# A change to a kernel

A Trainium2 kernel in raw Bass. Each change is traced through the code before it is run; then its result is given, and at the end why.

## The inputs

The reference program's inputs, by name, type and shape:

~~~text
L0_attn_x: float32 [8, 512, 128]
L0_attn_Wq_amp: float32 [128, 128]
L0_attn_Wk_amp: float32 [128, 128]
L0_attn_Wq_phi: float32 [128, 128]
L0_attn_Wk_phi: float32 [128, 128]
L0_attn_Wv: float32 [128, 128]
L0_attn_Wo: float32 [128, 128]
L0_attn_score_log_scale: float32 [16]
L0_ffn_Wqkv: float32 [384, 128]
L0_ffn_bqkv: float32 [384]
L0_ffn_Wo: float32 [128, 128]
L0_ffn_bo: float32 [128]
L0_ffn_g1: float32 [128]
L0_ffn_be1: float32 [128]
L0_ffn_g2: float32 [128]
L0_ffn_be2: float32 [128]
L0_ffn_Wg: float32 [8, 128]
L0_ffn_W1: float32 [8, 128, 512]
L0_ffn_b1: float32 [8, 512]
L0_ffn_W2: float32 [8, 512, 128]
L0_ffn_b2: float32 [8, 128]
L1_attn_Wq: float32 [128, 128]
L1_attn_bq: float32 [128]
L1_attn_Wk: float32 [128, 128]
L1_attn_bk: float32 [128]
L1_attn_Wv: float32 [128, 128]
L1_attn_bv: float32 [128]
L1_attn_Wo: float32 [128, 128]
L1_attn_bo: float32 [128]
L1_ffn_gate_w: float32 [8, 128]
L1_ffn_w1: float32 [8, 128, 352]
L1_ffn_w2: float32 [8, 352, 128]
L1_ffn_w3: float32 [8, 128, 352]
~~~

## The kernel

This version passes the check below. Parts that the changes do not touch are left out, as marked.

~~~python
from contextlib import ExitStack
import numpy as np
import concourse.bass as bass
from concourse import mybir
F32 = mybir.dt.float32
BF16 = mybir.dt.bfloat16
F16 = mybir.dt.float16
I32 = mybir.dt.int32
U32 = mybir.dt.uint32
ALU = mybir.AluOpType
ACT = mybir.ActivationFunctionType
X_AXIS = mybir.AxisListType.X
P = 128
B, S, D = 8, 512, 128
T = B * S
NT = T // P
NH = 16
HD = D // NH
MH = 4
MD = D // MH
E = 8
DF = 512
HID = 352
QT = S // P
GH = 4
# ... lines 26 to 28 left out
POS = P // B
# ... lines 30 to 36 left out
STACK_T = (F16, BF16)
KR = 48
SCALE0 = 256.0
SHIFT = (2.0 ** -14, 1.0)
(W_QA, W_KA, W_QP, W_KP, W_V0, W_O0, W_MQ, W_MK, W_MV, W_MO, W_Q1, W_K1, W_V1, W_O1) = range(14)
C_MQ, C_MK, C_Q1, C_K1, C_LS, C_PIH, C_EPS = range(7)
R_MV, R_MO, R_G1, R_BE1, R_G2, R_BE2, R_V1, R_O1 = range(8)
# ... lines 44 to 46 left out
    def __init__(self, sem, per=1, by=1):
        self.sem, self.per, self.by = sem, per, by
    def after(self, unit, k=0):
        return (n_of(unit) * self.per + k + 1) * self.by
    def done(self, unit):
        return (n_of(unit) + 1) * self.per * self.by
# ... lines 53 to 55 left out
    def __init__(self, turn, phase, cycle=2):
        self.turn, self.phase, self.cycle = turn, phase, cycle
# ... lines 58 to 79 left out
    def past(self, k):
        return not isinstance(self.turn, int) or self.n >= k
def in_steps(eng, units, depth, step, cycle=2, first=4):
    turns = (units - first) // cycle
    for t in range(first):
        step(Unit(t // cycle, t % cycle, cycle))
    with eng.Fori(0, turns) as i:
        for phase in range(cycle):
            step(Unit(i + first // cycle, phase, cycle))
    for t in range(first + cycle * turns, units + depth - 1):
        step(Unit(t // cycle, t % cycle, cycle))
def active(t, k, units):
    return not isinstance(t.turn, int) or 0 <= t.n - k < units
def wide(row):
    return row.unsqueeze(1).broadcast_to([P, QT, D])
def phase_resources(nc, ctx, phase):
    def sb(name, shape, dtype=F32):
        return ctx.enter_context(nc.sbuf_tensor(f"{phase}_{name}", shape, dtype))
# ... lines 98 to 111 left out
    def signal(name, per=1, by=1):
        sem = ctx.enter_context(nc.semaphore(f"{phase}_{name}"))
        numbers.append(sem.num)
        return Signal(sem, per, by)
    return sb, banks, signal
def setup(nc, k):
    with ExitStack() as ctx:
        sb, banks, signal = phase_resources(nc, ctx, "setup")
# ... lines 120 to 137 left out
        def _(sp):
# ... lines 139 to 142 left out
            rows = [k.arg["L0_ffn_bqkv"][2 * D:3 * D], k.arg["L0_ffn_bo"], k.arg["L0_ffn_g1"], k.arg["L0_ffn_be1"], k.arg["L0_ffn_g2"],
# ... lines 144 to 166 left out
        def _(pool):
# ... lines 168 to 183 left out
            pool.tensor_copy(k.identb[:, :], k.ident[:, :]).then_inc(ident_ready.sem, 1)
# ... lines 185 to 195 left out
            for n, m in enumerate(range(-(B - 1), B)):
                pool.wait_ge(base_set.sem, 16 + n)
                pool.affine_select(out=k.batch_mask[:, :], in_=k.batch_mask[:, :], compare_op=ALU.not_equal,
                                   fill=0.0, base=-POS * m, pattern=[[-1, P]], channel_multiplier=1)\
# ... lines 200 to 206 left out
        def _(pe):
            pe.wait_ge(ident_ready.sem, 1)
            for n in range(14):
                pe.wait_ge(raw_in[n].sem, 16)
                pe.transpose(turned_ps[:, n // 4, n % 4 * D:(n % 4 + 1) * D], wraw[:, n, :], k.ident[:, :])\
# ... lines 212 to 214 left out
            pe.transpose(turned_ps[:, 3, 256:256 + E], graw[:, 0, :], k.ident[0:E, 0:E])
            pe.transpose(turned_ps[:, 3, 256 + E:256 + 2 * E], graw[:, 1, :], k.ident[0:E, 0:E])\
              .then_inc(turned.sem, 1)
        @block.vector
        def _(dve):
            dve.memset(k.col[:, C_LS:C_LS + 1], float(np.log(SCALE0))).then_inc(scale_ready.sem, 1)
            dve.wait_ge(scale_exp.sem, 1)
            dve.tensor_scalar(k.hscale[:, :], k.hscale[:, :], float(HD) ** -0.5 * SCALE0 ** -2, None, ALU.mult)\
               .then_inc(scale_ready.sem, 1)
            dve.wait_ge(scale_ready.sem, 2)
def ln_stats(dve, src, stats, mv, stats_done, mv_done, unit, src_ready=None):
    if src_ready:
        dve.wait_ge(src_ready.sem, src_ready.done(unit))
    for j in range(QT):
        dve.bn_stats(stats[:, j, 0:6], src[:, j, :]).then_inc(stats_done.sem, 1)
    dve.wait_ge(stats_done.sem, stats_done.done(unit))
    dve.tensor_copy(stats[:, 0, 6:7], stats[:, 0, 0:1])
    for j in range(QT):
        dve.bn_aggr(mv[:, j, :], stats[:, j, 0:6]).then_inc(mv_done.sem, 1)
def ln_rstd(pool, k, mv, var_eps, rstd, mv_done, eps_done, rstd_done, unit):
    pool.wait_ge(mv_done.sem, mv_done.done(unit))
    pool.tensor_tensor(var_eps[:, :], mv[:, :, 1], k.ln_eps[:, :], ALU.add).then_inc(eps_done.sem, 1)
    pool.wait_ge(eps_done.sem, eps_done.done(unit))
    pool.tensor_tensor(rstd[:, :], var_eps[:, :], k.half[:, :], ALU.pow).then_inc(rstd_done.sem, 1)
def ln_apply(dve, dst, src, mv, rstd, rstd_done, xn_done, unit):
    dve.wait_ge(rstd_done.sem, rstd_done.done(unit))
    for j in range(QT):
        dve.tensor_scalar(dst[:, j, :], src[:, j, :], mv[:, j, 0:1], rstd[:, j:j + 1], ALU.subtract, ALU.mult)\
           .then_inc(xn_done.sem, 1)
def mix0(nc, k):
    UNITS = T // (QT * P)
    with ExitStack() as ctx:
# ... lines 247 to 263 stand in the diff
        y = sb("y", [P, 2, QT, D])
        yT = sb("yT", [P, QT * P])
        stats_a, stats_c = sb("stats_a", [P, QT, 7]), sb("stats_c", [P, QT, 7])
# ... lines 267 to 334 stand in the diff
                    .then_inc(res_g_done.sem, 1)
# ... lines 336 to 408 stand in the diff
                    pe.wait_ge(pT_ready.sem, pT_ready.done(u + 2))
# ... lines 410 to 569 stand in the diff
        c, t = divmod(n, NT)
        src = k.y[:, t, :] if layer == 0 else k.scaled[:, c, t, :]
        done = k.scattered[layer][n % 4]
        if n >= 4:
            pool.wait_ge(done.sem, n // 4 * 16)
        pool.indirect_dma_start(dst, bass.IndirectOffsetOnAxis(ap=k.rank_row[:, n:n + 1], axis=0), src, None)\
            .then_inc(done.sem, 16)
def norm1(nc, k):
    with ExitStack() as ctx:
        sb, banks, signal = phase_resources(nc, ctx, "norm1")
        z_tile = sb("z_tile", [P, 4, QT, D])
        xn = sb("xn", [P, 2, QT, D])
        xnT = sb("xnT", [P, 2, QT * P])
        stats, mv = sb("stats", [P, QT, 7]), sb("mv", [P, 2, QT, 2])
        var_eps, rstd = sb("var_eps", [P, 2, QT]), sb("rstd", [P, 2, QT])
        ps = banks("ps", 4)
        z_in = [signal(f"z_in{i}", by=16) for i in range(4)]
        summed, sum_kept = signal("summed"), signal("sum_kept")
        stats_done, mv_done, eps_done, rstd_done = signal("stats_done", QT), signal("mv_done", QT), signal("eps_done"), signal("rstd_done")
        xn_done, xn_kept, turned, turned_ready = signal("xn_done", QT), signal("xn_kept"), signal("turned"), signal("turned_ready")
        logits_ps, logits_done = signal("logits_ps"), signal("logits_done")
        block = ctx.enter_context(nc.Block())
        def here(u):
            return bass.ds(u.n * QT, QT)
        @block.sync
        def _(sp):
            def step(t):
                if t.past(4):
                    sp.wait_ge(xn_done.sem, xn_done.done(t - 4))
                    sp.wait_ge(sum_kept.sem, sum_kept.done(t - 4))
                sp.dma_start(z_tile[:, t.phase, :, :], k.z[bass.ds(t.n, 1), :, :].rearrange("b (j p) d -> p (b j) d", p=P))\
                  .then_inc(z_in[t.phase].sem, 16)
            in_steps(sp, B, 1, step, 4)
        @block.vector
        def _(dve):
            def step(t):
                if active(t, 0, B):
                    x_tile = z_tile[:, t.phase, :, :]
                    dve.wait_ge(z_in[t.phase].sem, (t.turn + 1) * 16)
                    dve.tensor_tensor(x_tile, x_tile, k.x_sum[:, here(t), :], ALU.add).then_inc(summed.sem, 1)
                    ln_stats(dve, x_tile, stats, mv[:, t.par, :, :], stats_done, mv_done, t, summed)
                if active(t, 1, B):
# ... lines 612 to 615 left out
                    ln_apply(dve, xn[:, u.par, :, :], z_tile[:, u.phase, :, :], mv[:, u.par, :, :], rstd[:, u.par, :],
                             rstd_done, xn_done, u)
                if active(t, 2, B):
                    u = t - 2
                    dve.wait_ge(logits_ps.sem, logits_ps.done(u))
                    dve.tensor_copy(k.logits[:, here(u), :], ps[:, 2 + u.par, 0:QT * E].rearrange("p (j e) -> p j e", j=QT))\
                       .then_inc(logits_done.sem, 1)
# ... lines 623 to 625 left out
            def step(t):
                ln_rstd(pool, k, mv[:, t.par, :, :], var_eps[:, t.par, :], rstd[:, t.par, :], mv_done, eps_done, rstd_done, t)
            in_steps(pool, B, 1, step, 4)
        @block.scalar
        def _(act):
            def step(t):
                act.wait_ge(summed.sem, summed.done(t))
                act.copy(k.x_sum[:, here(t), :], z_tile[:, t.phase, :, :]).then_inc(sum_kept.sem, 1)
                act.wait_ge(xn_done.sem, xn_done.done(t))
                act.copy(k.y[:, here(t), :], xn[:, t.par, :, :]).then_inc(xn_kept.sem, 1)
                act.wait_ge(turned.sem, turned.done(t))
                if t.past(2):
                    act.wait_ge(logits_ps.sem, logits_ps.done(t - 2))
                act.copy(xnT[:, t.par, :], ps[:, t.par, :]).then_inc(turned_ready.sem, 1)
# ... lines 640 to 660 left out
def prepare(nc, k, layer):
    COMP = 2 - layer
# ... lines 663 to 665 left out
    SPLIT = 3 if layer == 0 else 1
    DEPTH = SPLIT + 1
    FIRST = 6 if layer == 0 else 4
    with ExitStack() as ctx:
        sb, banks, signal = phase_resources(nc, ctx, f"prepare{layer}")
        x_tile = sb("x_tile", [P, 2, QT, D]) if layer == 0 else None
        xn = sb("xn", [P, 2, QT, D])
        xnT = sb("xnT", [P, QT * P])
        stats, mv = sb("stats", [P, QT, 7]), sb("mv", [P, QT, 2])
        var_eps, rstd = sb("var_eps", [P, QT]), sb("rstd", [P, QT])
# ... lines 676 to 678 left out
        if layer == 0:
            turn = sb("turn", [P, 2, S])
# ... lines 681 to 685 left out
        ps = banks("prep_ps", 7)
        XV, AMP, PHI, MS = 0, 1, 3, 5
        x_in = [signal(f"x_in{i}", by=16) for i in range(2)]
        stats_done, mv_done, eps_done, rstd_done = signal("stats_done", QT), signal("mv_done", QT), signal("eps_done"), signal("rstd_done")
        xn_done = signal("xn_done", QT if layer == 0 else 1)
        x_turned, xT_ready = signal("x_turned"), signal("xT_ready")
        projected, v_proj, v_ready = signal("projected"), signal("v_proj"), signal("v_ready")
# ... lines 693 to 715 left out
            def step(t):
                if layer == 0 and active(t, 0, B):
                    load(t)
                if active(t, DEPTH, B):
                    store(t - DEPTH)
# ... lines 721 to 874 left out
            def normalise(u):
                dve.wait_ge(inv_done.sem, inv_done.done(u))
                if u.past(1):
                    dve.wait_ge(vals_done.sem, vals_done.done(u - 1))
                dve.tensor_tensor(amp_n[:, :, :], amp[:, u.par, :, :], inv[:, :, :], ALU.mult).then_inc(amp_n_done.sem, 1)
# ... lines 880 to 944 left out
def route(nc, k, layer):
    COPIES = layer + 1
    W = COPIES * NT
# ... lines 948 to 950 left out
        sb, banks, signal = phase_resources(nc, ctx, f"route{layer}")
# ... lines 952 to 959 left out
        keep = sb("keep", [P, E, W])
# ... lines 961 to 971 left out
        probs = sb("probs", [P, NT, E])
        denom = sb("denom", [P, NT])
        share = sb("share", [P, COPIES, NT])
        ps = banks("route_ps", 2)
# ... lines 976 to 1063 left out
def experts(nc, k, layer):
# ... lines 1065 to 1067 left out
    src, dst = ((k.sorted0, k.done0), (k.sorted1, k.done1))[layer]
    LOADS = 5
    RING = 4
    with ExitStack() as ctx:
        sb, banks, signal = phase_resources(nc, ctx, f"experts{layer}")
        rows = sb("rows", [P, RING, 2, D])
# ... lines 1074 to 1081 left out
        ps = banks("experts_ps", 8)
        TURN, OUT = 0, 7
# ... lines 1084 to 1089 left out
        DEPTH = 3
# ... lines 1091 to 1123 left out
            def step(t):
                if active(t, 0, TL):
                    load(t)
                if active(t, 5, TL):
                    store(t - 5)
# ... lines 1129 to 1223 left out
            def step(t):
                if active(t, 1, TL):
                    into_hidden(t - 1)
                if active(t, 0, TL):
                    turn(t)
                if active(t, 2, TL):
                    out_of_hidden(t - 2)
# ... lines 1231 to 1235 left out
def attend(nc, k, layer):
    UNITS = B * NG
    RING = 4
    HP = GH // 2
    KM = KR + 2
    MCH, SCH = 5, 5
    stacks = ((k.q_stack, k.k_stack), (k.q_stack1, k.k_stack1))[layer]
    w_o = (W_O0, W_O1)[layer]
    half_t, shift = STACK_T[layer], SHIFT[layer]
    ident_half = (k.identh, k.identb)[layer]
    with ExitStack() as ctx:
        sb, banks, signal = phase_resources(nc, ctx, f"attend{layer}")
# ... lines 1248 to 1250 left out
        neg_max = sb("neg_max", [P, 2, 2, HP, QT])
        max_parts = sb("max_parts", [P, 2, 2, 2, HP * QT], half_t)
        maxT = sb("maxT", [2 * GH * QT, 2, P], half_t)
        probs = sb("probs", [P, 2, 2 * SCH, S])
# ... lines 1255 to 1259 left out
        x_tile = sb("x_tile", [P, 2, QT, D]) if layer == 0 else None
        ps = banks("attend_ps", 8)
        MAXB, PROB, MIX, TURN = 0, 4, 6, 7
# ... lines 1263 to 1266 left out
        scored, maxed = signal("scored", 2 * MCH), signal("maxed", MCH)
# ... lines 1268 to 1270 left out
        prob_ps, exped, masked = signal("prob_ps", 2 * SCH), signal("exped", 2 * SCH), signal("masked", QT)
        mixed, mixT_ready, mix_turned, inv_done, context_done = (signal(x) for x in ("mixed", "mixT_ready", "mix_turned", "inv_done", "context_done"))
        context_turned, contextT_ready, projected, added = (signal(x) for x in ("context_turned", "contextT_ready", "projected", "added"))
        x_in = [signal(f"x_in{i}", by=16) for i in range(2)]
# ... lines 1275 to 1284 left out
        DEPTH = 6
# ... lines 1286 to 1638 left out
    k.arg, k.out = dict(zip(names, args)), out
# ... lines 1640 to 1642 left out
        def sb(name, shape, dtype=F32):
            return ctx.enter_context(nc.sbuf_tensor(name, shape, dtype))
        k.x_flat = k.arg["L0_attn_x"]
# ... lines 1646 to 1650 left out
        k.wT = sb("wT", [P, 14, D])
        k.gateT = sb("gateT", [P, 2, E])
        k.row = sb("row", [P, 8, D])
        k.col = sb("col", [P, 7])
        k.hscale = sb("hscale", [P, NH])
        k.ident, k.identb = sb("ident", [P, P]), sb("identb", [P, P], BF16)
        k.identh, k.stairs = sb("identh", [P, P], F16), sb("stairs", [P, 2 * P], BF16)
        k.batch_mask = sb("batch_mask", [P, P], BF16)
        k.before, k.ones, k.head_mean = sb("before", [P, P]), sb("ones", [P, P]), sb("head_mean", [P, P])
        k.half, k.ln_eps = sb("half", [P, QT]), sb("ln_eps", [P, QT])
        k.counted_i, k.counted = sb("counted_i", [P, 64], I32), sb("counted", [P, 64])
        k.logits = sb("logits", [P, NT, E])
# ... lines 1663 to 1669 left out
        for phase in phases or PHASES:
# ... lines 1671 to 1696 left out
~~~

## The check

Each version is built for the chip and then run in the instruction-level simulator with its race detector on. The run must end, and the outputs must be finite and agree with the reference within bounds. A version can fail by a data race, a semaphore race, a deadlock, NaN or inf, wrong values, a read of memory that it has not written, or a refusal by the build. The simulator fills memory that was never written with NaN and refuses most reads of bytes that still belong to an earlier tile.

## Change 1, to the kernel above

~~~diff
--- before.py
+++ after.py
@@ -247,17 +247,22 @@
         sb, banks, signal = phase_resources(nc, ctx, "mix0")
         zeros = sb("zeros", [P, ROWS * D // P])
         x_tile = sb("x_tile", [P, 2, QT, D])
-        xn = sb("xn", [P, 2, QT, D])
+        xn = sb("xn", [P, 4, QT, D])
         xnT = sb("xnT", [P, QT * P])
         qT = sb("qT", [P, 2, QT * P])
-        k_heads = sb("k_heads", [P, 2, QT, MH, P])
-        v = sb("v", [P, 2, QT, D])
-        probs = sb("probs", [P, 2, MH, P])
+        kT = sb("kT", [P, 2, QT * P])
+        v = sb("v", [P, 4, QT, D])
+        score = sb("score", [P, 2, QT, MH, B])
+        top = sb("top", [P, QT * MH])
+        sums = sb("sums", [P, QT * MH])
+        same = sb("same", [P, P])
+        probs = sb("probs", [P, QT, MH, P])
         probsT = sb("probsT", [P, 2, MH, P])
-        neg_max = sb("neg_max", [P, 2, MH])
-        sums = sb("sums", [P, 2, MH])
-        rsums = sb("rsums", [P, 2, MH])
         mixedT = sb("mixedT", [P, QT * P])
+        v_bias, v_bias_wide = sb("v_bias", [P, 1]), sb("v_bias_wide", [P, P])
+        bias_row, bias_left = sb("bias_row", [P, D]), sb("bias_left", [P, D])
+        bias_split = sb("bias_split", [P, 3, D], BF16)
+        bias_parts, ones_b = sb("bias_parts", [96, D], BF16), sb("ones_b", [96, P], BF16)
         res = sb("res", [P, 2, QT, D])
         res_n = sb("res_n", [P, QT, D])
         res_g = sb("res_g", [P, QT, D])
@@ -267,68 +272,71 @@
         mv_a, mv_c = sb("mv_a", [P, QT, 2]), sb("mv_c", [P, QT, 2])
         ve_a, ve_c = sb("ve_a", [P, QT]), sb("ve_c", [P, QT])
         rstd_a, rstd_c = sb("rstd_a", [P, QT]), sb("rstd_c", [P, QT])
+        shift_a, shift_c = sb("shift_a", [P, QT]), sb("shift_c", [P, QT])
         ps = banks("mix_ps", 8)
-        XV, Q, K_, SC, PT, MX, OUT = 0, 1, 2, 3, 5, 6, 7
+        XQ, KV, SC, PT, MO = 0, 1, 2, 6, 7
         x_in = [signal(f"x_in{i}", B, 16) for i in range(2)]
-        heads_zero = signal("heads_zero")
+        v_bias_in = signal("v_bias_in", by=16)
+        same_set, bias_set = signal("same_set"), signal("bias_set")
+        bias_wide, bias_ps, bias_step, bias_rows = signal("bias_wide"), signal("bias_ps"), signal("bias_step"), signal("bias_rows", 3)
         zero_set, zero_out = signal("zero_set"), signal("zero_out", by=16)
         stats_a_done, mv_a_done = signal("stats_a_done", QT), signal("mv_a_done", QT)
-        eps_a_done, rstd_a_done = signal("eps_a_done"), signal("rstd_a_done")
+        eps_a_done, rstd_a_done, shift_a_done = signal("eps_a_done"), signal("rstd_a_done"), signal("shift_a_done")
         xn_done = signal("xn_done", QT)
         x_turned, xT_ready = signal("x_turned"), signal("xT_ready")
         q_proj, k_proj, v_proj = signal("q_proj"), signal("k_proj"), signal("v_proj")
-        q_ready, v_ready = signal("q_ready"), signal("v_ready")
-        k_ready_act, k_ready_dve = signal("k_ready_act", 2), signal("k_ready_dve", 2)
-        scored, maxed = signal("scored", QT), signal("maxed", QT)
-        exped, sums_inv, normed = signal("exped", QT * MH), signal("sums_inv", QT), signal("normed", QT)
-        p_turned, pT_ready, mixed = signal("p_turned", QT), signal("pT_ready", QT), signal("mixed", QT)
-        mixT_ready, projected, res_done, res_bias = (signal(x) for x in ("mixT_ready", "projected", "res_done", "res_bias"))
+        q_ready, k_ready, v_ready = signal("q_ready"), signal("k_ready"), signal("v_ready")
+        scored, score_kept = signal("scored", QT), signal("score_kept", QT)
+        topped, lowered, exped, summed, sums_inv, normed = (signal(x) for x in ("topped", "lowered", "exped", "summed", "sums_inv", "normed"))
+        spread, p_turned, pT_ready, mixed = signal("spread", QT), signal("p_turned", QT), signal("pT_ready", QT), signal("mixed", QT)
+        mixT_ready, projected, res_done = (signal(x) for x in ("mixT_ready", "projected", "res_done"))
         stats_c_done, mv_c_done = signal("stats_c_done", QT), signal("mv_c_done", QT)
-        eps_c_done, rstd_c_done = signal("eps_c_done"), signal("rstd_c_done")
+        eps_c_done, rstd_c_done, shift_c_done = signal("eps_c_done"), signal("rstd_c_done"), signal("shift_c_done")
         res_n_done, res_g_done, y_ready = signal("res_n_done", QT), signal("res_g_done"), signal("y_ready")
         y_kept = [signal(f"y_kept{i}", 1, 16) for i in range(2)]
         y_turned, yT_ready, logits_ps, logits_done = (signal(x) for x in ("y_turned", "yT_ready", "logits_ps", "logits_done"))
-        DEPTH = 4
+        DEPTH = 6
+        steps = [Unit(t // 4, t % 4, 4) for t in range(UNITS + DEPTH - 1)]
         block = ctx.enter_context(nc.Block())
+        def columns(j):
+            return slice(j * P, (j + 1) * P)
         @block.sync
         def _(sp):
             def load(u):
                 if u.past(2):
                     sp.wait_ge(xn_done.sem, xn_done.done(u - 2))
                 for b in range(B):
-                    src = k.x_flat[b, bass.ds(u.n * (QT * POS), QT * POS), :]
+                    src = k.x_flat[b, u.n * (QT * POS):(u.n + 1) * (QT * POS), :]
                     sp.dma_start(x_tile[b * POS:(b + 1) * POS, u.par, :, :],
                                  src.rearrange("(j s) d -> s j d", j=QT)).then_inc(x_in[u.par].sem, 16)
             def keep(u):
                 sp.wait_ge(y_ready.sem, y_ready.done(u))
-                sp.dma_start(k.y[:, bass.ds(u.n * QT, QT), :], y[:, u.par, :, :]).then_inc(y_kept[u.par].sem, 16)
+                sp.dma_start(k.y[:, u.n * QT:(u.n + 1) * QT, :], y[:, u.par, :, :]).then_inc(y_kept[u.par].sem, 16)
             fills = [(dst, a, min(8, TILES[layer] - a)) for layer, dst in enumerate((k.sorted0, k.sorted1))
                      for a in range(0, TILES[layer], 8)]
             def fill(dst, a, m):
                 sp.dma_start(dst[a * ROWS:(a + m) * ROWS, :].rearrange("(a p r) d -> p a (r d)", a=m, p=P),
                              zeros[:, :].unsqueeze(1).broadcast_to([P, m, ROWS * D // P])).then_inc(zero_out.sem, 16)
-            def step(t):
+            for t in steps:
                 if active(t, 0, UNITS):
                     load(t)
-                if isinstance(t.turn, int) and 1 <= t.n < 4:
+                if t.n == 0:
+                    sp.dma_start(v_bias[:, :], k.arg["L0_ffn_bqkv"][2 * D:3 * D].rearrange("(d o) -> d o", o=1))\
+                      .then_inc(v_bias_in.sem, 16)
+                if 1 <= t.n < 4:
                     sp.wait_ge(zero_set.sem, 1)
                     for f in fills[t.n - 1::3]:
                         fill(*f)
-                if active(t, 3, UNITS):
-                    keep(t - 3)
-            in_steps(sp, UNITS, DEPTH, step)
+                if active(t, 5, UNITS):
+                    keep(t - 5)
             for i in range(2):
                 sp.wait_ge(y_kept[i].sem, 16 * UNITS // 2)
             sp.wait_ge(zero_out.sem, 16 * len(fills))
         @block.gpsimd
         def _(pool):
             pool.memset(zeros[:, :], 0.0).then_inc(zero_set.sem, 1)
-            for half in range(2):
-                pool.memset(k_heads[:, half, :, :, :], 0.0).then_inc(heads_zero.sem, 1)
-            def add_bias(u):
-                pool.wait_ge(res_done.sem, res_done.done(u))
-                pool.tensor_tensor(res[:, u.par, :, :], res[:, u.par, :, :], wide(k.row[:, R_MO, :]), ALU.add)\
-                    .then_inc(res_bias.sem, 1)
+            pool.memset(bias_parts[:, :], 0.0).then_inc(bias_set.sem, 1)
+            pool.memset(ones_b[:, :], 1.0).then_inc(bias_set.sem, 1)
             def gain_and_bias(u):
                 pool.wait_ge(res_n_done.sem, res_n_done.done(u))
                 pool.tensor_tensor(res_g[:, :, :], res_n[:, :, :], wide(k.row[:, R_G1, :]), ALU.mult)\
@@ -336,73 +344,160 @@
                 pool.wait_ge(res_g_done.sem, res_g_done.done(u))
                 if u.past(2):
                     pool.wait_ge(y_turned.sem, y_turned.done(u - 2))
-                    pool.wait_ge(y_kept[u.par].sem, (u - 2).pair * 16 + 16)
+                    pool.wait_ge(y_kept[u.par].sem, (u - 2).n // 2 * 16 + 16)
                 pool.tensor_tensor(y[:, u.par, :, :], res_g[:, :, :], wide(k.row[:, R_BE1, :]), ALU.add)\
                     .then_inc(y_ready.sem, 1)
-            def step(t):
+            def spread_out(u, j):
+                if j == 0:
+                    pool.wait_ge(same_set.sem, 1)
+                    pool.wait_ge(normed.sem, normed.done(u))
+                if u.past(1):
+                    pool.wait_ge(p_turned.sem, p_turned.after(u - 1, j))
+                pool.tensor_tensor(probs[:, j, :, :].rearrange("p h (b s) -> p h b s", b=B),
+                                   score[:, u.par, j, :, :].unsqueeze(3).broadcast_to([P, MH, B, POS]),
+                                   same[:, :].rearrange("p (b s) -> p b s", b=B).unsqueeze(1).broadcast_to([P, MH, B, POS]),
+                                   ALU.mult).then_inc(spread.sem, 1)
+            for t in steps:
+                if active(t, 5, UNITS):
+                    gain_and_bias(t - 5)
+                if active(t, 2, UNITS):
+                    spread_out(t - 2, 0)
+                    spread_out(t - 2, 1)
+                if active(t, 4, UNITS):
+                    if (t - 4).past(1):
+                        pool.wait_ge(res_n_done.sem, res_n_done.done(t - 5))
+                    ln_rstd(pool, k, mv_c, ve_c, rstd_c, mv_c_done, eps_c_done, rstd_c_done, t - 4)
+                if active(t, 2, UNITS):
+                    spread_out(t - 2, 2)
+                    spread_out(t - 2, 3)
                 if active(t, 0, UNITS):
+                    if t.past(1):
+                        pool.wait_ge(xn_done.sem, xn_done.done(t - 1))
                     ln_rstd(pool, k, mv_a, ve_a, rstd_a, mv_a_done, eps_a_done, rstd_a_done, t)
-                if active(t, 2, UNITS):
-                    add_bias(t - 2)
-                    ln_rstd(pool, k, mv_c, ve_c, rstd_c, mv_c_done, eps_c_done, rstd_c_done, t - 2)
-                    gain_and_bias(t - 2)
-            in_steps(pool, UNITS, DEPTH, step)
         @block.scalar
         def _(act):
-            def exponentials(u, j):
-                act.wait_ge(maxed.sem, maxed.after(u, j))
-                if u.past(1) or j >= 2:
-                    act.wait_ge(p_turned.sem, p_turned.after(u, j - 2))
-                for h in range(MH):
-                    act.activation(probs[:, j % 2, h, :], ps[:, SC + j % 2, h * P:(h + 1) * P], ACT.Exp,
-                                   bias=neg_max[:, j % 2, h:h + 1], accum_out=sums[:, j % 2, h:h + 1])\
-                       .then_inc(exped.sem, 1)
             def copy_probs(u, j):
                 act.wait_ge(p_turned.sem, p_turned.after(u, j))
                 if u.past(1) or j >= 2:
                     act.wait_ge(mixed.sem, mixed.after(u, j - 2))
                 act.copy(probsT[:, j % 2, :, :], ps[:, PT, :]).then_inc(pT_ready.sem, 1)
-            def copy_xT(u):
-                act.wait_ge(x_turned.sem, x_turned.done(u))
-                if u.past(1):
-                    act.wait_ge(v_proj.sem, v_proj.done(u - 1))
-                act.copy(xnT[:, :], ps[:, XV, :]).then_inc(xT_ready.sem, 1)
-            def keys(u):
-                act.wait_ge(k_proj.sem, k_proj.done(u))
-                act.wait_ge(heads_zero.sem, 2)
-                for h in range(2):
-                    rows = slice(MD * h, MD * (h + 1))
-                    act.activation(k_heads[rows, u.par, :, h, :],
-                                   ps[rows, K_, :].rearrange("p (j t) -> p j t", j=QT), ACT.Identity,
-                                   bias=k.col[rows, C_MK:C_MK + 1]).then_inc(k_ready_act.sem, 1)
-            def copy_mixed(u):
-                act.wait_ge(mixed.sem, mixed.done(u))
-                if u.past(1):
-                    act.wait_ge(projected.sem, projected.done(u - 1))
-                act.copy(mixedT[:, :], ps[:, MX, :]).then_inc(mixT_ready.sem, 1)
-            def copy_yT(u):
-                act.wait_ge(y_turned.sem, y_turned.done(u))
-                if u.past(1):
-                    act.wait_ge(logits_ps.sem, logits_ps.done(u - 1))
-                act.copy(yT[:, :], ps[:, PT, :]).then_inc(yT_ready.sem, 1)
-            def step(t):
-                for j in range(QT + 1):
-                    if active(t, 1, UNITS):
-                        if j < QT:
-                            exponentials(t - 1, j)
-                        if j >= 1:
-                            copy_probs(t - 1, j - 1)
-                    if j == 1 and active(t, 0, UNITS):
-                        copy_xT(t)
-                    if j == 3 and active(t, 0, UNITS):
-                        keys(t)
+            for t in steps:
                 if active(t, 1, UNITS):
-                    copy_mixed(t - 1)
+                    u = t - 1
+                    act.wait_ge(shift_a_done.sem, shift_a_done.done(u))
+                    if u.past(4):
+                        act.wait_ge(res_done.sem, res_done.done(u - 4))
+                    for j in range(QT):
+                        act.activation(xn[:, u.phase, j, :], x_tile[:, u.par, j, :], ACT.Identity, bias=shift_a[:, j:j + 1],
+                                       scale=rstd_a[:, j:j + 1]).then_inc(xn_done.sem, 1)
                 if active(t, 3, UNITS):
-                    copy_yT(t - 3)
-            in_steps(act, UNITS, DEPTH, step)
+                    copy_probs(t - 3, 0)
+                if active(t, 1, UNITS):
+                    u = t - 1
+                    act.wait_ge(x_turned.sem, x_turned.done(u))
+                    if u.past(1):
+                        act.wait_ge(v_proj.sem, v_proj.done(u - 1))
+                    act.copy(xnT[:, :], ps[:, XQ, :]).then_inc(xT_ready.sem, 1)
+                if active(t, 2, UNITS):
+                    u = t - 2
+                    act.wait_ge(lowered.sem, lowered.done(u))
+                    eight = score[:, u.par, :, :, :].rearrange("p j h b -> p (j h b)")
+                    act.activation(eight, eight, ACT.Exp).then_inc(exped.sem, 1)
+                if active(t, 3, UNITS):
+                    copy_probs(t - 3, 1)
+                if active(t, 1, UNITS):
+                    u = t - 1
+                    act.wait_ge(k_proj.sem, k_proj.done(u))
+                    if u.past(2):
+                        act.wait_ge(scored.sem, scored.done(u - 2))
+                    act.activation(kT[:, u.par, :], ps[:, KV, :], ACT.Identity, bias=k.col[:, C_MK:C_MK + 1]).then_inc(k_ready.sem, 1)
+                if active(t, 3, UNITS):
+                    u = t - 3
+                    copy_probs(u, 2)
+                    copy_probs(u, 3)
+                    act.wait_ge(mixed.sem, mixed.done(u))
+                    if u.past(1):
+                        act.wait_ge(projected.sem, projected.done(u - 1))
+                    act.copy(mixedT[:, :], ps[:, MO, :]).then_inc(mixT_ready.sem, 1)
+                if active(t, 5, UNITS):
+                    u = t - 5
+                    act.wait_ge(y_turned.sem, y_turned.done(u))
+                    if u.past(1):
+                        act.wait_ge(logits_ps.sem, logits_ps.done(u - 1))
+                    act.copy(yT[:, :], ps[:, PT, :]).then_inc(yT_ready.sem, 1)
+                if active(t, 4, UNITS):
+                    u = t - 4
+                    act.wait_ge(shift_c_done.sem, shift_c_done.done(u))
+                    if u.past(1):
+                        act.wait_ge(res_g_done.sem, res_g_done.done(u - 1))
+                    for j in range(QT):
+                        act.activation(res_n[:, j, :], res[:, u.par, j, :], ACT.Identity, bias=shift_c[:, j:j + 1],
+                                       scale=rstd_c[:, j:j + 1]).then_inc(res_n_done.sem, 1)
         @block.tensor
         def _(pe):
+            def mask(u):
+                if u.past(1):
+                    pe.wait_ge(score_kept.sem, score_kept.done(u - 1))
+                for h in range(MH):
+                    pe.matmul(ps[:, SC + h, :], k.identb[:, :], k.batch_mask[:, :].unsqueeze(1).broadcast_to([P, QT, P]),
+                              start=True, stop=False)
+            def scores(u, j):
+                if j == 0:
+                    pe.wait_ge(q_ready.sem, q_ready.done(u))
+                    pe.wait_ge(k_ready.sem, k_ready.done(u))
+                for h in range(MH):
+                    rows = slice(MD * h, MD * (h + 1))
+                    mm = pe.matmul(ps[:, SC + h, columns(j)], qT[rows, u.par, columns(j)], kT[rows, u.par, columns(j)],
+                                   start=False, stop=(j == QT - 1))
+                    if h == MH - 1:
+                        mm.then_inc(scored.sem, 1)
+            def turn_x(u):
+                pe.wait_ge(xn_done.sem, xn_done.done(u))
+                if u.past(1):
+                    pe.wait_ge(q_ready.sem, q_ready.done(u - 1))
+                for j in range(QT):
+                    mm = pe.transpose(ps[:, XQ, columns(j)], xn[:, u.phase, j, :], k.ident[:, :])
+                mm.then_inc(x_turned.sem, 1)
+            def project_k(u):
+                pe.wait_ge(xT_ready.sem, xT_ready.done(u))
+                if u.past(1):
+                    pe.wait_ge(v_ready.sem, v_ready.done(u - 1))
+                pe.matmul(ps[:, KV, :], k.wT[:, W_MK, :], xnT[:, :], start=True, stop=True).then_inc(k_proj.sem, 1)
+            def project_q(u):
+                pe.matmul(ps[:, XQ, :], k.wT[:, W_MQ, :], xnT[:, :], start=True, stop=True).then_inc(q_proj.sem, 1)
+            def project_v(u):
+                pe.wait_ge(k_ready.sem, k_ready.done(u))
+                for j in range(QT):
+                    mm = pe.matmul(ps[:, KV, columns(j)], xnT[:, columns(j)], k.wT[:, W_MV, :], start=True, stop=True)
+                mm.then_inc(v_proj.sem, 1)
+            def turn_probs(u, j):
+                pe.wait_ge(spread.sem, spread.after(u, j))
+                if j >= 1:
+                    pe.wait_ge(pT_ready.sem, pT_ready.after(u, j - 1))
+                elif u.past(3):
+                    pe.wait_ge(logits_done.sem, logits_done.done(u - 3))
+                elif u.past(1):
+                    pe.wait_ge(pT_ready.sem, pT_ready.done(u - 1))
+                for h in range(MH):
+                    mm = pe.transpose(ps[:, PT, columns(h)], probs[:, j, h, :], k.ident[:, :])
+                mm.then_inc(p_turned.sem, 1)
+            def mix(u, j):
+                pe.wait_ge(pT_ready.sem, pT_ready.after(u, j))
+                if j == 0:
+                    pe.wait_ge(v_ready.sem, v_ready.done(u))
+                    if u.past(1):
+                        pe.wait_ge(res_done.sem, res_done.done(u - 1))
+                for h in range(MH):
+                    mm = pe.matmul(ps[MD * h:MD * (h + 1), MO, columns(j)], v[:, u.phase, j, MD * h:MD * (h + 1)],
+                                   probsT[:, j % 2, h, :], start=True, stop=True)
+                mm.then_inc(mixed.sem, 1)
+            def project_out(u):
+                pe.wait_ge(mixT_ready.sem, mixT_ready.done(u))
+                pe.wait_ge(bias_rows.sem, bias_rows.done(0))
+                pe.matmul(ps[:, MO, :], ones_b[:, :], bias_parts[:, :].unsqueeze(1).broadcast_to([96, QT, D]), start=True, stop=False)
+                for j in range(QT):
+                    mm = pe.matmul(ps[:, MO, columns(j)], mixedT[:, columns(j)], k.wT[:, W_MO, :], start=False, stop=True)
+                mm.then_inc(projected.sem, 1)
             def turn_y(u):
                 pe.wait_ge(y_ready.sem, y_ready.done(u))
                 if active(u, -2, UNITS):
@@ -410,160 +505,137 @@
                 if u.past(1):
                     pe.wait_ge(logits_done.sem, logits_done.done(u - 1))
                 for j in range(QT):
-                    mm = pe.transpose(ps[:, PT, j * P:(j + 1) * P], y[:, u.par, j, :], k.ident[:, :])
+                    mm = pe.transpose(ps[:, PT, columns(j)], y[:, u.par, j, :], k.ident[:, :])
                 mm.then_inc(y_turned.sem, 1)
             def logits(u):
                 pe.wait_ge(yT_ready.sem, yT_ready.done(u))
                 for j in range(QT):
-                    mm = pe.matmul(ps[:, PT, j * E:(j + 1) * E], yT[:, j * P:(j + 1) * P], k.gateT[:, 0, :],
-                                   start=True, stop=True)
+                    mm = pe.matmul(ps[:, PT, j * E:(j + 1) * E], yT[:, columns(j)], k.gateT[:, 0, :], start=True, stop=True)
                 mm.then_inc(logits_ps.sem, 1)
-            def project_out(u):
-                pe.wait_ge(mixT_ready.sem, mixT_ready.done(u))
-                if u.past(1):
-                    pe.wait_ge(res_done.sem, res_done.done(u - 1))
-                for j in range(QT):
-                    mm = pe.matmul(ps[:, OUT, j * P:(j + 1) * P], mixedT[:, j * P:(j + 1) * P], k.wT[:, W_MO, :],
-                                   start=True, stop=True)
-                mm.then_inc(projected.sem, 1)
-            def turn_x(u):
-                pe.wait_ge(xn_done.sem, xn_done.done(u))
-                if u.past(1):
-                    pe.wait_ge(v_ready.sem, v_ready.done(u - 1))
-                for j in range(QT):
-                    mm = pe.transpose(ps[:, XV, j * P:(j + 1) * P], xn[:, u.par, j, :], k.ident[:, :])
-                mm.then_inc(x_turned.sem, 1)
-            def project_qk(u):
-                pe.wait_ge(xT_ready.sem, xT_ready.done(u))
-                if u.past(1):
-                    pe.wait_ge(q_ready.sem, q_ready.done(u - 1))
-                    pe.wait_ge(k_ready_act.sem, k_ready_act.done(u - 1))
-                    pe.wait_ge(k_ready_dve.sem, k_ready_dve.done(u - 1))
-                pe.matmul(ps[:, K_, :], k.wT[:, W_MK, :], xnT[:, :], start=True, stop=True).then_inc(k_proj.sem, 1)
-                pe.matmul(ps[:, Q, :], k.wT[:, W_MQ, :], xnT[:, :], start=True, stop=True).then_inc(q_proj.sem, 1)
-            def project_v(u):
-                for j in range(QT):
-                    mm = pe.matmul(ps[:, XV, j * P:(j + 1) * P], xnT[:, j * P:(j + 1) * P], k.wT[:, W_MV, :],
-                                   start=True, stop=True)
-                mm.then_inc(v_proj.sem, 1)
-            def scores(u, j):
-                if j == 0:
-                    pe.wait_ge(q_ready.sem, q_ready.done(u))
-                    pe.wait_ge(k_ready_act.sem, k_ready_act.done(u))
-                    pe.wait_ge(k_ready_dve.sem, k_ready_dve.done(u))
-                if u.past(1) or j >= 2:
-                    pe.wait_ge(exped.sem, exped.after(u, MH * (j - 1) - 1))
-                pe.matmul(ps[:, SC + j % 2, :], qT[:, u.par, j * P:(j + 1) * P], k_heads[:, u.par, j, :, :],
-                          start=True, stop=False)
-                pe.matmul(ps[:, SC + j % 2, :], k.identb[:, :],
-                          k.batch_mask[:, :].unsqueeze(1).broadcast_to([P, MH, P]), start=False, stop=True)\
-                  .then_inc(scored.sem, 1)
-            def turn_probs(u, j):
-                pe.wait_ge(normed.sem, normed.after(u, j))
-                if j >= 1:
-                    pe.wait_ge(pT_ready.sem, pT_ready.after(u, j - 1))
-                elif u.past(3):
-                    pe.wait_ge(logits_done.sem, logits_done.done(u - 3))
-                elif u.past(1):
-                    pe.wait_ge(pT_ready.sem, pT_ready.done(u - 1))
-                for h in range(MH):
-                    mm = pe.transpose(ps[:, PT, h * P:(h + 1) * P], probs[:, j % 2, h, :], k.ident[:, :])
-                mm.then_inc(p_turned.sem, 1)
-            def mix(u, j):
-                pe.wait_ge(pT_ready.sem, pT_ready.after(u, j))
-                if j == 0:
-                    pe.wait_ge(v_ready.sem, v_ready.done(u))
-                    if u.past(1):
-                        pe.wait_ge(mixT_ready.sem, mixT_ready.done(u - 1))
-                for h in range(MH):
-                    mm = pe.matmul(ps[MD * h:MD * (h + 1), MX, j * P:(j + 1) * P],
-                                   v[:, u.par, j, MD * h:MD * (h + 1)], probsT[:, j % 2, h, :],
-                                   start=True, stop=True)
-                mm.then_inc(mixed.sem, 1)
-            def step(t):
-                for j in range(QT + 2):
-                    if active(t, 1, UNITS):
-                        for i in (0, 1) if j == 0 else (j + 1,):
-                            if i < QT:
-                                scores(t - 1, i)
-                        if 1 <= j <= QT:
-                            turn_probs(t - 1, j - 1)
-                        if j >= 2:
-                            mix(t - 1, j - 2)
-                    if j == 0 and active(t, 2, UNITS):
-                        project_out(t - 2)
-                    if j == 1 and active(t, 0, UNITS):
-                        turn_x(t)
-                    if j == 2 and active(t, 0, UNITS):
-                        project_qk(t)
-                    if j == 3 and active(t, 0, UNITS):
-                        project_v(t)
-                if active(t, 3, UNITS):
-                    turn_y(t - 3)
-                    logits(t - 3)
-            in_steps(pe, UNITS, DEPTH, step)
+            pe.wait_ge(bias_wide.sem, 1)
+            pe.matmul(ps[:, MO, 0:D], v_bias_wide[:, :], k.wT[:, W_MO, :], start=True, stop=True).then_inc(bias_ps.sem, 1)
+            for t in steps:
+                projects, softmaxes, mixes = (active(t, n, UNITS) for n in (1, 2, 3))
+                if softmaxes:
+                    mask(t - 2)
+                    scores(t - 2, 0)
+                    scores(t - 2, 1)
+                if mixes:
+                    turn_probs(t - 3, 0)
+                if projects:
+                    turn_x(t - 1)
+                if softmaxes:
+                    scores(t - 2, 2)
+                    scores(t - 2, 3)
+                if mixes:
+                    turn_probs(t - 3, 1)
+                    mix(t - 3, 0)
+                if projects:
+                    project_k(t - 1)
+                    project_q(t - 1)
+                if mixes:
+                    turn_probs(t - 3, 2)
+                    mix(t - 3, 1)
+                if projects:
+                    project_v(t - 1)
+                if mixes:
+                    turn_probs(t - 3, 3)
+                    mix(t - 3, 2)
+                    mix(t - 3, 3)
+                if active(t, 5, UNITS):
+                    turn_y(t - 5)
+                if mixes:
+                    project_out(t - 3)
+                if active(t, 5, UNITS):
+                    logits(t - 5)
         @block.vector
         def _(dve):
-            def evacuate(u):
-                dve.wait_ge(k_proj.sem, k_proj.done(u))
-                for h in range(2, MH):
-                    rows = slice(MD * h, MD * (h + 1))
-                    dve.wait_ge(heads_zero.sem, 2)
-                    dve.tensor_scalar(k_heads[rows, u.par, :, h, :], ps[rows, K_, :].rearrange("p (j t) -> p j t", j=QT),
-                                      k.col[rows, C_MK:C_MK + 1], None, ALU.add).then_inc(k_ready_dve.sem, 1)
-                dve.wait_ge(q_proj.sem, q_proj.done(u))
-                dve.tensor_scalar(qT[:, u.par, :], ps[:, Q, :], k.col[:, C_MQ:C_MQ + 1], float(MD) ** -0.5,
-                                  ALU.add, ALU.mult).then_inc(q_ready.sem, 1)
-                dve.wait_ge(v_proj.sem, v_proj.done(u))
-                if u.past(2):
-                    dve.wait_ge(mixed.sem, mixed.done(u - 2))
-                dve.tensor_tensor(v[:, u.par, :, :], ps[:, XV, :].rearrange("p (j d) -> p j d", j=QT),
-                                  wide(k.row[:, R_MV, :]), ALU.add).then_inc(v_ready.sem, 1)
-            def maxima(u, j):
+            dve.tensor_scalar(same[:, :], k.batch_mask[:, :], 0.0, None, ALU.is_equal).then_inc(same_set.sem, 1)
+            dve.wait_ge(v_bias_in.sem, 16)
+            dve.tensor_scalar(v_bias_wide[:, :], k.ones[:, :], v_bias[:, :], None, ALU.mult).then_inc(bias_wide.sem, 1)
+            def split_bias():
+                dve.wait_ge(bias_ps.sem, 1)
+                dve.tensor_tensor(bias_row[:, :], ps[:, MO, 0:D], k.row[:, R_MO, :], ALU.add).then_inc(bias_step.sem, 1)
+                dve.wait_ge(bias_step.sem, 1)
+                dve.tensor_copy(bias_split[:, 0, :], bias_row[:, :]).then_inc(bias_step.sem, 1)
+                dve.wait_ge(bias_step.sem, 2)
+                dve.tensor_tensor(bias_left[:, :], bias_row[:, :], bias_split[:, 0, :], ALU.subtract).then_inc(bias_step.sem, 1)
+                dve.wait_ge(bias_step.sem, 3)
+                dve.tensor_copy(bias_split[:, 1, :], bias_left[:, :]).then_inc(bias_step.sem, 1)
+                dve.wait_ge(bias_step.sem, 4)
+                dve.tensor_tensor(bias_split[:, 2, :], bias_left[:, :], bias_split[:, 1, :], ALU.subtract).then_inc(bias_step.sem, 1)
+                dve.wait_ge(bias_step.sem, 5)
+                dve.wait_ge(bias_set.sem, 2)
+                for n in range(3):
+                    dve.tensor_copy(bias_parts[32 * n:32 * n + 1, :], bias_split[32 * n:32 * n + 1, n, :]).then_inc(bias_rows.sem, 1)
+            def keep_scores(u, j):
                 dve.wait_ge(scored.sem, scored.after(u, j))
-                dve.tensor_reduce(neg_max[:, j % 2, :], ps[:, SC + j % 2, :].rearrange("p (h t) -> p h t", h=MH),
-                                  X_AXIS, ALU.max, negate=True).then_inc(maxed.sem, 1)
-            def normalise(u, j):
-                dve.wait_ge(exped.sem, exped.after(u, MH * (j + 1) - 1))
-                dve.reciprocal(rsums[:, j % 2, :], sums[:, j % 2, :]).then_inc(sums_inv.sem, 1)
-                dve.wait_ge(sums_inv.sem, sums_inv.after(u, j))
-                p = probs[:, j % 2, :, :]
-                dve.tensor_tensor(p, p, rsums[:, j % 2, :].unsqueeze(2).broadcast_to([P, MH, P]), ALU.mult)\
-                   .then_inc(normed.sem, 1)
-            def step(t):
+                if j == 0 and u.past(2):
+                    dve.wait_ge(spread.sem, spread.done(u - 2))
+                dve.tensor_reduce(score[:, u.par, j, :, :], ps[:, SC:SC + MH, columns(j)].rearrange("p h (b s) -> p h b s", b=B),
+                                  X_AXIS, ALU.max).then_inc(score_kept.sem, 1)
+            def lower(u):
+                rows = score[:, u.par, :, :, :].rearrange("p j h b -> p (j h) b")
+                dve.wait_ge(score_kept.sem, score_kept.done(u))
+                dve.tensor_reduce(top[:, :], rows, X_AXIS, ALU.max).then_inc(topped.sem, 1)
+                dve.wait_ge(topped.sem, topped.done(u))
+                dve.tensor_tensor(rows, rows, top[:, :].unsqueeze(2).broadcast_to([P, QT * MH, B]), ALU.subtract)\
+                   .then_inc(lowered.sem, 1)
+            def normalise(u):
+                rows = score[:, u.par, :, :, :].rearrange("p j h b -> p (j h) b")
+                dve.wait_ge(exped.sem, exped.done(u))
+                dve.tensor_reduce(sums[:, :], rows, X_AXIS, ALU.add).then_inc(summed.sem, 1)
+                dve.wait_ge(summed.sem, summed.done(u))
+                dve.reciprocal(sums[:, :], sums[:, :]).then_inc(sums_inv.sem, 1)
+                dve.wait_ge(sums_inv.sem, sums_inv.done(u))
+                dve.tensor_tensor(rows, rows, sums[:, :].unsqueeze(2).broadcast_to([P, QT * MH, B]), ALU.mult).then_inc(normed.sem, 1)
+            def shift(out, mv, rstd, rstd_done, shift_done, u):
+                dve.wait_ge(rstd_done.sem, rstd_done.done(u))
+                dve.scalar_tensor_tensor(out=out[:, :], in0=mv[:, :, 0], scalar=-1.0, in1=rstd[:, :], op0=ALU.mult, op1=ALU.mult)\
+                   .then_inc(shift_done.sem, 1)
+            for t in steps:
+                if t.n == 1:
+                    split_bias()
+                if active(t, 1, UNITS):
+                    shift(shift_a, mv_a, rstd_a, rstd_a_done, shift_a_done, t - 1)
+                if active(t, 2, UNITS):
+                    for j in range(QT):
+                        keep_scores(t - 2, j)
+                    lower(t - 2)
+                if active(t, 4, UNITS):
+                    u = t - 4
+                    dve.wait_ge(projected.sem, projected.done(u))
+                    if u.past(2):
+                        dve.wait_ge(res_n_done.sem, res_n_done.done(u - 2))
+                    dve.tensor_tensor(res[:, u.par, :, :], ps[:, MO, :].rearrange("p (j d) -> p j d", j=QT), xn[:, u.phase, :, :],
+                                      ALU.add).then_inc(res_done.sem, 1)
+                if active(t, 2, UNITS):
+                    normalise(t - 2)
+                if active(t, 1, UNITS):
+                    u = t - 1
+                    dve.wait_ge(q_proj.sem, q_proj.done(u))
+                    if u.past(2):
+                        dve.wait_ge(scored.sem, scored.done(u - 2))
+                    dve.tensor_scalar(qT[:, u.par, :], ps[:, XQ, :], k.col[:, C_MQ:C_MQ + 1], float(MD) ** -0.5,
+                                      ALU.add, ALU.mult).then_inc(q_ready.sem, 1)
+                if active(t, 4, UNITS):
+                    ln_stats(dve, res[:, t.par, :, :], stats_c, mv_c, stats_c_done, mv_c_done, t - 4, res_done)
+                if active(t, 1, UNITS):
+                    u = t - 1
+                    dve.wait_ge(v_proj.sem, v_proj.done(u))
+                    if u.past(4):
+                        dve.wait_ge(mixed.sem, mixed.done(u - 4))
+                    dve.tensor_copy(v[:, u.phase, :, :], ps[:, KV, :].rearrange("p (j d) -> p j d", j=QT)).then_inc(v_ready.sem, 1)
                 if active(t, 0, UNITS):
-                    dve.wait_ge(x_in[t.par].sem, (t.pair + 1) * (16 * B))
+                    dve.wait_ge(x_in[t.par].sem, (t.n // 2 + 1) * (16 * B))
                     ln_stats(dve, x_tile[:, t.par, :, :], stats_a, mv_a, stats_a_done, mv_a_done, t)
-                for j in range(QT + 1):
-                    if active(t, 1, UNITS):
-                        if j >= 1:
-                            normalise(t - 1, j - 1)
-                        for i in (0, 1) if j == 0 else (j + 1,):
-                            if i < QT:
-                                maxima(t - 1, i)
-                    if j == 0 and active(t, 2, UNITS):
-                        u = t - 2
-                        dve.wait_ge(projected.sem, projected.done(u))
-                        dve.tensor_tensor(res[:, u.par, :, :], ps[:, OUT, :].rearrange("p (j d) -> p j d", j=QT),
-                                          xn[:, u.par, :, :], ALU.add).then_inc(res_done.sem, 1)
-                    if j == 1 and active(t, 0, UNITS):
-                        ln_apply(dve, xn[:, t.par, :, :], x_tile[:, t.par, :, :], mv_a, rstd_a, rstd_a_done, xn_done, t)
-                    if j == 3 and active(t, 2, UNITS):
-                        dve.wait_ge(res_bias.sem, res_bias.done(t - 2))
-                        ln_stats(dve, res[:, t.par, :, :], stats_c, mv_c, stats_c_done, mv_c_done, t - 2)
-                    if j == 4 and active(t, 2, UNITS):
-                        u = t - 2
-                        if u.past(1):
-                            dve.wait_ge(res_g_done.sem, res_g_done.done(u - 1))
-                        ln_apply(dve, res_n, res[:, u.par, :, :], mv_c, rstd_c, rstd_c_done, res_n_done, u)
-                if active(t, 0, UNITS):
-                    evacuate(t)
-                if active(t, 3, UNITS):
-                    dve.wait_ge(logits_ps.sem, logits_ps.done(t - 3))
-                    dve.tensor_copy(k.logits[:, bass.ds((t - 3).n * QT, QT), :],
-                                    ps[:, PT, 0:QT * E].rearrange("p (j e) -> p j e", j=QT))\
-                       .then_inc(logits_done.sem, 1)
-            in_steps(dve, UNITS, DEPTH, step)
+                if active(t, 4, UNITS):
+                    shift(shift_c, mv_c, rstd_c, rstd_c_done, shift_c_done, t - 4)
+                if active(t, 5, UNITS):
+                    u = t - 5
+                    dve.wait_ge(logits_ps.sem, logits_ps.done(u))
+                    dve.tensor_copy(k.logits[:, u.n * QT:(u.n + 1) * QT, :],
+                                    ps[:, PT, 0:QT * E].rearrange("p (j e) -> p j e", j=QT)).then_inc(logits_done.sem, 1)
 def scatter(pool, k, layer, copies):
     dst = (k.sorted0, k.sorted1)[layer]
     for n in copies:
~~~

### Trace

1. The diff by hunk, all in mix0.
   - Buffers: `xn` and `v` go to four slots, and `k_heads` becomes `kT`. `score`, `top`, `same`, `shift_a/c` and the bias tiles are new. `probs` is one slot per j.
   - Banks: XQ 0, KV 1, SC 2–5, PT 6, MO 7. DEPTH is 6 and the loop is unrolled over `steps`.
   - SP: loads `v_bias`; stores move to t-5.
   - Pool: `spread_out` is added and `add_bias` removed.
   - ACT: normalises `xn` and `res_n`, and applies one Exp to `score`.
   - PE: `mask`, per-head `scores`, and a bias matmul into MO.
   - DVE: `split_bias`, `keep_scores`, `lower`, `normalise`, `shift`.

2. Sizes. UNITS = 4096/512 = 8, so `steps` has 13 entries. Removing `k_heads` frees 16 KiB per partition. The additions to `xn`, `v`, `probs` and `kT` are 4 KiB each, and the small tiles add a few KiB. Growth is small.

3. Does the arithmetic still match? `affine_select` puts 0 in `batch_mask` wherever p - c is a multiple of POS = 16. Each row therefore has one open column per 16-column group. `X_AXIS, ALU.max` over s in `p h (b s)` picks it, provided the unseen fill is strongly negative. `same` is `is_equal` 0 on that mask, so `spread_out` puts the eight weights back in their columns. Softmax weights sum to 1, so the v bias moves past the mix as `v_bias` times W_MO. Its source `L0_ffn_bqkv[2D:3D]` is entry 0 of `rows`, which is R_MV. The three bf16 parts sit on partitions 0, 32 and 64 of a zeroed 96-row tile. Values hold.

4. First writers. `bias_parts` and `ones_b` are memset, and DVE waits `bias_set` 2. PE waits `bias_wide` 1, DVE waits `v_bias_in` 16, and SP issues that load at t=0. `project_out` waits `bias_rows.done(0)` = 3. MO is read by `split_bias` at t=1. The first `mix(0, 0)` waits `v_ready(0)`, which DVE raises later in the same step, so the bank is free. No unwritten read.

5. Can the queues block one another? A middle step, t=6:
   - ACT's `xn` for unit 5 needs `shift_a_done(5)`, the first thing DVE does. That needs Pool's rstd from the end of step 5.
   - PE does `mask(4)`, scores 0 and 1, `turn_probs(3,0)`, then `turn_x(5)`. Its inputs come from step 5 or from that ACT line.
   - DVE's four `keep_scores` need scores 2 and 3, which follow `turn_x`. ACT's Exp needs `lowered(4)`, and `normed` then releases Pool's `spread_out`.
   - `spread_out(4,2)` waits `p_turned.after(3,2)`, supplied by PE after `project_q`.
   - `turn_y(1)` needs `y_ready(1)` and `pT_ready.done(3)`; ACT's four copies supply the latter. `project_out(3)` follows, then `logits(1)`.

   At t=0 and t=1 the bias chain has its producers ahead of it. At t=12 only unit 7's y work remains. No cycle appears.

6. Buffer reuse. `xn` slot u%4 is rewritten after `res_done(u-4)`, and `v` after `mixed(u-4)`. `score` waits `spread.done(u-2)`; for u=2 that is 4, all of unit 0. `rstd_a` is rewritten after `xn_done(u-1)`. `shift_a` for u waits on that rstd, so ACT's read of the old shift is ordered. `res` waits `res_n_done(u-2)`, and `probs[:, j]` waits `p_turned.after(u-1, j)`. These close.

7. Banks outside SC. In XQ, the transpose waits `q_ready(u-1)` and `project_q` follows `xT_ready`. In KV, `project_k` waits `v_ready(u-1)` and `project_v` waits `k_ready(u)`. In MO, `mix` waits `res_done(u-1)` and `project_out` waits `mixT_ready`. In PT, each `turn_probs` waits the previous copy; for u=3 it waits `logits_done(0)`. Each bank has its reader finished before the next PE write.

8. SC, four banks, each holding all four j. `mask(u)` writes banks 2–5, 512 columns each, with `start=True`. It waits `score_kept.done(u-1)`, which covers reuse across units. Within a unit, `scores(u, j)` writes `ps[:, SC + h, columns(j)]` for h = 0..3, and the last matmul raises `scored`. The row tiles of one j go to different banks, so PE against itself is fine.

9. What separates DVE's read of column block j from PE's write of block j+1? For u=0 at t=2, PE issues `scores(0,0)` and then `scores(0,1)`. The only waits are `q_ready` and `k_ready`, and both are under `if j == 0`. After the fourth matmul `scored` is 1. DVE passes `scored.after(0, 0)` = 1 and reads `ps[:, SC:SC + MH, columns(0)]`, banks 2–5 on all 128 partitions. PE meanwhile writes columns 128–255 of banks 2, 3, 4, 5. No wait on `score_kept` stands between them; on PE it is waited on only in `mask`. The bytes are disjoint but the bank and quadrants are the same.

10. Does disjointness excuse it? The Trainium skill's PSUM page says it does not: a TensorE write with a VectorE read on one bank and quadrant collides even at disjoint columns, and semaphores must guard by bank. The removed code alternated `SC + j % 2` and waited on `exped` before reusing a bank. The same overlap recurs for blocks 2 and 3: `scores(t-2, 3)` follows `scores(t-2, 2)` without a wait while `keep_scores(u, 2)` may run. It repeats in every unit.

11. Mid-group read: blocks 0–2 are read before the `stop` of block 3. The PSUM page allows a synchronised read of a partial sum on the hardware; the missing order against the next write is a fault.

12. Weighing. Values, first writes, space and queue order close. The fault met first is the unordered PE write and DVE read in banks 2–5, from unit 0 on. Whether a checker working by bytes rather than banks would report it is the remaining doubt. The forecast is a PSUM bank conflict between `scores` and `keep_scores`.

Verdict before the run: it fails with a data race (chance of passing: 36 in 100).

### Result

The version failed with a data race.

~~~text
PsumBankConflict: PSUM bank conflict (core 0): DVE READ(mix0_mix_ps) and the earlier PE WRITE(mix0_mix_ps) both use PSUM bank 2, partitions 0-31, and nothing orders them: the earlier instruction is PE instruction #36 and engine DVE is only synchronized with PE instructions through #35.
Prior Instruction I-859 :  PE Matmult out=[dt.float32@mix0_mix_ps_set+1152:[[4096, 128], [1, 128]]] in=[dt.float32@mix0_kT_set+128:[[1024, 32], [1, 128]], dt.float32@mix0_qT_set+128:[[1024, 32], [1, 128]]] start_tensor_calc=False stop_tensor_calc=False tile_size=(32, 128) tile_position=(0, 0) 
Current Instruction I-1703 : DVE TensorReduce wait:S[mix0_scored]>=1 out=[dt.float32@mix0_score_set:[[256, 128], [1, 32]]] in=[dt.float32@mix0_mix_ps_set+1024:[[4096, 128], [512, 4], [16, 8], [1, 16]]] op=AluOpType.max axis=AxisListType.X  update:S[mix0_score_kept]++1
~~~

## Trying a fix

Step 9 found this. I-859 is PE's write of unit 0's column block 1 in bank 2, instruction #36; I-1703 is `keep_scores(0, 0)`, released by `mix0_scored` at 1 and ordered only through #35. Waiting for `scored.done(u)` lets all four blocks finish first; `mask` already guards the next unit.

~~~diff
--- before.py
+++ after.py
@@ -570,5 +570,5 @@
                     dve.tensor_copy(bias_parts[32 * n:32 * n + 1, :], bias_split[32 * n:32 * n + 1, n, :]).then_inc(bias_rows.sem, 1)
             def keep_scores(u, j):
-                dve.wait_ge(scored.sem, scored.after(u, j))
+                dve.wait_ge(scored.sem, scored.done(u))
                 if j == 0 and u.past(2):
                     dve.wait_ge(spread.sem, spread.done(u - 2))
~~~

Every DVE read of banks 2 to 5 now follows all score matmuls of its unit, and `mask(u + 1)` follows `score_kept.done(u)`. `keep_scores(u, 3)` already needed the same count and DVE does nothing else between the four reads, so no queue cycle is added. Space and values are unchanged. The other banks and buffers recount as ordered. The remaining risk is a second fault hidden by the early stop, so passing is likely but not certain. Chance of passing: 84 in 100.

The patched version stopped with an error in the simulator.

~~~text
RuntimeError: I-972: start=False matmul into mix0_mix_ps outside an open accumulation group in that PSUM bank (none started, already stopped, or the data belongs to another group): missing start=True?
~~~

### A second try, on top of the first

The bank conflict of the first try is gone; the run now goes on to a fault that it hid. Counting waits and matmuls on PE from I-859 puts I-972 at `project_out(0)`, block 1. The bias matmul, I-970, opens a group over all of bank MO. Block 0, I-971, has `start=False, stop=True` and closes that group, so block 1 finds none open. The change added this bias matmul and kept `stop=True` on each of the four blocks. Only the last block may stop the group, as `scores` already does with `stop=(j == QT - 1)`. `start=True` per block would drop the bias, so it is no cure. `project_v`, `mix` and `logits` start each block themselves and need nothing.

~~~diff
--- before.py
+++ after.py
@@ -497,5 +497,5 @@
                 pe.matmul(ps[:, MO, :], ones_b[:, :], bias_parts[:, :].unsqueeze(1).broadcast_to([96, QT, D]), start=True, stop=False)
                 for j in range(QT):
-                    mm = pe.matmul(ps[:, MO, columns(j)], mixedT[:, columns(j)], k.wT[:, W_MO, :], start=False, stop=True)
+                    mm = pe.matmul(ps[:, MO, columns(j)], mixedT[:, columns(j)], k.wT[:, W_MO, :], start=False, stop=(j == QT - 1))
                 mm.then_inc(projected.sem, 1)
             def turn_y(u):
~~~

One group now spans the bias matmul and all four blocks of bank MO, and DVE reads it only after `projected`, raised by the block that stops it. The same pattern in `scores` already ran for units 0 and 1 before I-972. Counts, space and order stay the same. What remains is code after unit 0's output projection that no run has reached, chiefly the normalisation and the logits; their waits recount as closed. Chance of passing: 87 in 100.

The patched version passed the check.

The passing run bears out both edits: the bank conflict is gone, and the group of MO stays open through block 3. The first edit cures the conflict that a chip would meet. The second only meets the simulator's rule for groups: the matmuls, their order and their `start` flags stay the same. Neither was run on a chip. It gives up DVE's reads of blocks 0 and 1 while PE does `turn_probs(t - 3, 0)` and `turn_x(t - 1)`. Neither edit was shown to pass alone.

## Why change 1 failed

The Trainium skill's PSUM page decides the first fault: TensorE and VectorE must be ordered by bank × quadrant, not by address. Before the change, blocks alternated between two banks through `SC + j % 2`, and PE waited on `exped` before it reused one.

The second fault is one of the accumulation group. The simulator tracks it here over all of bank MO: `start=True` opens it, `stop=True` closes it, and the later `start=False` matmul is refused. Before the change, `project_out` had no bias matmul and each block opened and closed its own group. By the same page the stop flag has no observable effect on the chip, where the bits stay set until the next `first_mm`; this fault is therefore one of the simulator's rule.

On a chip an overlap in time raises `PSUM_COLLISION` and the read mostly returns wrong data, by the same page.

The trace in hindsight. Steps 8 to 10 decided the first fault and hold. The first run settles step 12's doubt, "Whether a checker working by bytes rather than banks would report it": it reports by bank, on disjoint columns. Step 7 looked at MO for readers and writers, and step 11 looked at `stop` for the scores alone; neither followed the flags of `project_out` from block to block, where the second fault lay. Step 3's softmax argument rested on the "unseen fill"; the patched version's passing run agrees with it.

To carry over. When a change lets another engine read one column block of PSUM banks while matmuls still fill the other blocks, check for waits, on either side, that keep the read and every matmul into the same bank and quadrant apart, not only those into the bytes read. When it puts one opening matmul in front of several `start=False` blocks in the same bank and quadrants, check that only the last block stops the group, as the simulator's rule for groups requires.
